# A change to a kernel

A Trainium2 kernel in raw Bass. Each change is traced through the code before it is run; then its result is given, and at the end why.

## The inputs

From the reference program:

~~~python
kernel_name = 'mk_gnn_preln_d1_gnn_r64_26ff06'
~~~

The reference program's inputs, by name, type and shape:

~~~text
x: float32 [100000, 64]
src: int32 [25000]
dst: int32 [25000]
edge_attr_4: float32 [25000, 4]
L0_gnn_deg_hist: float32 [11]
L0_gnn_weight: float32 [1, 64, 64]
L0_gnn_W_e: float32 [3, 64]
L0_gnn_b_e: float32 [64]
L0_gnn_W_pre: float32 [192, 64]
L0_gnn_b_pre: float32 [64]
L0_gnn_W_post: float32 [832, 64]
L0_gnn_b_post: float32 [64]
L0_gnn_W_ih: float32 [192, 64]
L0_gnn_W_hh: float32 [192, 64]
L0_gnn_b_ih: float32 [192]
L0_gnn_b_hh: float32 [192]
~~~

## The kernel

This version passes the check below. Parts that the changes do not touch are left out, as marked.

~~~python
import concourse.bass as bass
from concourse import mybir
from contextlib import ExitStack
NODES, C, EDGES = 100000, 64, 25000
P = 128
BLOCKS = 25
GROUPS = 32
ROWS = P * GROUPS
STRIDE = (NODES - ROWS) // (BLOCKS - 1)
CHUNKS = 4
GC = GROUPS // CHUNKS
TILES = 8
EB = P * TILES
HALF = EB // 2
TH = TILES // 2
ALL_TILES = BLOCKS * TILES
EDGES_PADDED = BLOCKS * EB
RC = EDGES_PADDED // P
OUT_OF_RANGE = 1 << 20
BIG = 1.5e38
EPS = 1e-5
PARTS = 3
AR = 5
# ... lines 24 to 29 stand in the diff
    def times(self, per, plus=0):
        c = per * self.off + plus
        return c if self.j is None else self.j * (2 * per) + c
    def pair(self, per):
        c = per * (self.off // 2 + 1)
        return c if self.j is None else self.j * per + c
    def next(self, n=1):
        return At(self.j, self.off + n)
    @property
    def par(self):
        return self.off % 2
def wait(e, sem, value):
# ... lines 42 to 49 stand in the diff
    with ctx:
        def sb(name, shape, dt=f32):
            return ctx.enter_context(nc.sbuf_tensor(name, shape, dt))
# ... lines 53 to 56 left out
        cnt_rows = nc.dram_tensor("cnt_rows", (P, RC), f32, kind="Internal").ap()
        keep_rows = nc.dram_tensor("keep_rows", (P, RC), bf16, kind="Internal").ap()
        attr_rows = nc.dram_tensor("attr_rows", (PARTS * AR, P, RC), bf16, kind="Internal").ap()
        wau_rows = nc.dram_tensor("wau_rows", (AR, PARTS, C), bf16, kind="Internal").ap()
        late_cell = nc.dram_tensor("late_cell", (BLOCKS, 1), i32, kind="Internal").ap()
        parked = nc.dram_tensor("parked", (BLOCKS, P, TILES * C), f32, kind="Internal").ap()
        bias_rows = nc.dram_tensor("bias_rows", (1, PARTS, 4 * C), bf16, kind="Internal").ap()
        GIDX = sb("GIDX", [P, ALL_TILES * 2], i32)
        SIDX = sb("SIDX", [P, ALL_TILES], i32)
        COEFS = sb("COEFS", [P, ALL_TILES, 4])
        ID = sb("ID", [P, P])
        DW = sb("DW", [P, 4, P])
        DB = sb("DB", [P, 4])
# ... lines 70 to 77 stand in the diff
        ATT = [sb(f"ATT{i}", [P, EB], bf16) for i in range(2)]
        X = [sb(f"X{i}", [P, GROUPS, C]) for i in range(2)]
        XN = [sb(f"XN{i}", [P, GROUPS, C]) for i in range(2)]
        OUT = sb("OUT", [P, GROUPS, C])
        SQ = sb("SQ", [P, GROUPS, C])
# ... lines 83 to 85 left out
        T = sb("T", [P, 512])
# ... lines 87 to 90 left out
        SUM = sb("SUM", [P, GROUPS + 2 * TILES])
        MEAN = sb("MEAN", [P, GROUPS + 2 * TILES])
# ... lines 93 to 107 left out
        S = sb("S", [P, EB])
# ... lines 109 to 121 left out
        SIX = [sb(f"SIX{i}", [P, TILES], i32) for i in range(2)]
        TIN = pb("TIN", [P, 512])
        TOUT = pb("TOUT", [P, 512])
        GATE = pb("GATE", [P, 4, 512])
# ... lines 126 to 146 stand in the diff
        CARRY = sb("CARRY", [1, P + 1])
        LAST = sb("LAST", [P, 1])
        CNT_R = sb("CNT_R", [P, RC])
        CNT_T = sb("CNT_T", [RC // 2, 2, P])
        AE = spare[:, 4 * RC:(4 + AR) * RC].rearrange("p (k c) -> p k c", k=AR)
# ... lines 152 to 175 stand in the diff
        DH = sb("DH", [P, 11])
        LDH = sb("LDH", [P, 11])
        AVG = sb("AVG", [P, 1])
        IAVG = sb("IAVG", [P, 1])
        LG = sb("LG", [P, ALL_TILES])
# ... lines 181 to 188 stand in the diff
            vt_done vt_copied qk_done qk_evac scan_done st_done ms_read v_ready std_ready
            t2_done t2_copied o_done od_done t3_done t3_copied g_done sig_g gru_u tanh_g mix_done res_done
            gathered0 gathered1 scattered0 scattered1 late_made late_saved late_loaded any_late park_loaded park_index park_done gather_index scatter_index count_seen""".split()
        q = {n: sem(n) for n in names}
        x_loaded, stored, att_loaded, gathered, scattered = (
            [q[n + "0"], q[n + "1"]] for n in ("x_loaded", "stored", "att_loaded", "gathered", "scattered"))
# ... lines 195 to 217 stand in the diff
            return ap.unsqueeze(len(ap.shape)).to_broadcast(list(ap.shape) + [n])
        E0 = GROUPS
# ... lines 220 to 247 stand in the diff
            for j in range(PARTS):
                for i in range(PARTS):
                    at = (j * PARTS + i) * AR
                    sp.dma_start(WAUG[at:at + AR, 0:C], wau_rows[:, j, :]).then_inc(q["split_loaded"], 16)
                    n += 1
            for a in range(2):
                sp.dma_start(SBIAS[0:PARTS, a, :], bias_rows[0, :, :]).then_inc(q["split_loaded"], 16)
# ... lines 255 to 258 left out
            def load_attributes(b):
                start = b.times(EB)
                start = start if isinstance(start, int) else sp.snap(start)
                wait(sp, q["qk_done"], b.next(-1).times(2))
                for j in range(PARTS):
                    sp.dma_start(ATT[b.par][j * PARTS * AR:(j + 1) * PARTS * AR, :], attr_flat[:, bass.ds(start, EB)])\
# ... lines 265 to 285 stand in the diff
                step(At(j, 3))
            step(At(None, BLOCKS - 1), more=False)
            sp.wait_ge(stored[0], At(None, BLOCKS - 1).pair(16))
            sp.sem_inc(q["blocks_final"], 1)
        @block.gpsimd
        def _(pool):
# ... lines 292 to 295 left out
            pool.memset(ONESB[:, :], 1.0)
            pool.memset(SELK[:, :], 0.0)
# ... lines 298 to 305 stand in the diff
            pool.iota(IDX[:, :], pattern=[[1, RC]], base=0, channel_multiplier=RC,
# ... lines 307 to 317 stand in the diff
            FIRST = 5
            def gather(b, part):
                if part == 0:
                    at = b.times(2 * TILES)
                    at = at if isinstance(at, int) else pool.snap(at)
                    pool.tensor_copy(IX[b.par][:, :], GIDX[:, bass.ds(at, 2 * TILES)]).then_inc(q["gather_index"], 1)
# ... lines 324 to 331 left out
                            bass.IndirectOffsetOnAxis(IX[b.par][:, 2 * t + w:2 * t + w + 1], 0),
                            bounds_check=bound, oob_is_err=False).then_inc(gathered[b.par], 16)
            def keep_x(b):
                pool.tensor_copy(XD[b.par][:, :, :], XG[b.par][:, :, 0, :]).then_inc(q["xd_kept"], 1)
            def centre_edges(b):
                seen(q["means_ready"], b.times(2, 1))
                wait_h = b.times(1)
                if not (isinstance(wait_h, int) and wait_h <= 0):
                    seen(q["h_kept"], wait_h)
                pool.tensor_tensor(EC[:, :, :, :].rearrange("p t w c -> p (t w) c"),
                                   XG[b.par][:, :, :, :].rearrange("p t w c -> p (t w) c"),
                                   spread(MEAN[:, E0:E1], C), ALU.subtract).then_inc(q["ec_ready"], 1)
            def centre_rows(b):
                seen(q["means_ready"], b.times(2, 2))
                wait_td = b.next(-1).times(CHUNKS)
                if not (isinstance(wait_td, int) and wait_td <= 0):
                    seen(q["td_done"], wait_td)
                pool.tensor_tensor(XN[b.par][:, :, :], X[b.par][:, :, :], spread(MEAN[:, 0:E0], C), ALU.subtract)\
                    .then_inc(q["xc_ready"], 1)
# ... lines 351 to 379 left out
            def step(i, rows=True, more=True, ends=True):
                if ends:
                    finish(i.next(-2))
                if more:
                    gather(i.next(2), 0)
                else:
                    keep_x(i)
                if rows:
                    centre_edges(i.next())
                    centre_rows(i.next())
                if ends:
                    scatter(i.next(-2))
                if more:
                    gather(i.next(2), 1)
            for b in range(2):
                for part in range(2):
                    gather(At(None, b), part)
                if b == 0:
                    centre_edges(At(None, 0))
# ... lines 399 to 404 stand in the diff
            step(At(None, BLOCKS - 3))
            step(At(None, BLOCKS - 2), more=False)
            finish(At(None, BLOCKS - 3))
# ... lines 408 to 413 left out
            for par in range(2):
                pool.wait_ge(scattered[par], 16 * TILES * ((BLOCKS + 1 - par) // 2))
# ... lines 416 to 431 left out
        def _(dve):
            done = [0]
            base = [At(None, 0), 0]
            def chained(ins):
                ins.then_inc(q["chain"], 1)
                done[0] += 1
            def settle():
                dve.wait_ge(q["chain"], base[0].times(PER_STEP, base[1] + done[0]))
            def link(ins):
                chained(ins)
                settle()
            made = {}
            def making(name, ins):
                chained(ins)
                made[name] = done[0]
# ... lines 447 to 562 stand in the diff
                making("sum_e", dve.tensor_reduce(SUM[:, E0:E1], xg, AX, ALU.add))
            def edge_means(b):
                after("sum_e")
                ts(MEAN[:, E0:E1], SUM[:, E0:E1], 1.0 / C, None, ALU.mult).then_inc(q["means_ready"], 1)
            def row_sums(b):
                dve.wait_ge(x_loaded[b.par], b.pair(16))
                making("sum", dve.tensor_reduce(SUM[:, 0:E0], X[b.par][:, :, :], AX, ALU.add))
            def row_means(b):
                after("sum")
                ts(MEAN[:, 0:E0], SUM[:, 0:E0], 1.0 / C, None, ALU.mult).then_inc(q["means_ready"], 1)
            def edge_squares(b):
                dve.wait_ge(q["squares"], b.times(2, 1))
                making("ssq_e", dve.tensor_reduce(SSQ[:, E0:E1], ESQ[:, :, :], AX, ALU.add))
            def row_squares(b):
                dve.wait_ge(q["squares"], b.times(2, 2))
                making("ssq", dve.tensor_reduce(SSQ[:, 0:E0], SQ[:, :, :], AX, ALU.add))
            def variance(b):
                after("ssq")
                ts(VAR[:, :], SSQ[:, :], 1.0 / C, EPS, ALU.mult, ALU.add).then_inc(q["var_ready"], 1)
            def rstd(b):
                dve.wait_ge(q["sd_ready"], b.times(1, 1))
                making("rstd", dve.reciprocal(RSTD[:, :], VAR[:, :]))
            def normalise(b):
                after("rstd")
                tt(XN[b.par][:, :, :], XN[b.par][:, :, :], spread(RSTD[:, 0:E0], C), ALU.mult).then_inc(q["xn_done"], 1)
            def coefficients(b):
                at = b.times(TILES)
                at = at if isinstance(at, int) else dve.snap(at)
                making("coef", ts(COEF[b.par][:, :, :], COEFS[:, bass.ds(at, TILES), :], 1.0, None, ALU.mult))
            def weights(b):
                after("coef")
                rs = RSTD[:, E0:E1].rearrange("p (t w) -> p t w", w=2)
                making("rw", tt(RW[:, :, :], rs, spread(COEF[b.par][:, :, 3], 2), ALU.mult))
            def weighted(b):
                after("rw")
                wait(dve, q["vt_done"], b.times(2))
                stt(V[:, :, :].rearrange("p t (w c) -> p t w c", w=2), EC[:, :, :, :], 0.0, spread(RW[:, :, :], C),
                    ALU.max, ALU.mult).then_inc(q["norm_done"], 1)
# ... lines 601 to 689 left out
            def step(i, new=True, old=True):
# ... lines 691 to 765 left out
                    edge_mix_less(p)
                mix_plus(i, 3)
# ... lines 768 to 785 stand in the diff
            base[:] = [At(None, 1), at_one - PER_STEP]
            step(At(None, 1))
# ... lines 788 to 807 left out
        def _(act):
            def act_on(out_, in_, func, **kw):
                return act.activation(out_, in_, func, **kw)
            act.wait_ge(q["setup_loaded"], SETUP_LOADS)
# ... lines 812 to 819 stand in the diff
                act_on(ESQ[:, :, :], EC[:, :, :, :].rearrange("p t w c -> p (t w) c"), ACT.Square)\
                    .then_inc(q["squares"], 1)
                act.wait_ge(q["xc_ready"], b.times(1, 1))
                act_on(SQ[:, :, :], XN[b.par][:, :, :], ACT.Square).then_inc(q["squares"], 1)
            def roots(i, new=True, cur=True):
                if cur:
                    act.wait_ge(q["v_ready"], i.times(1, 1))
                    act_on(MS[:, :, C:P], MS[:, :, C:P], ACT.Sqrt).then_inc(q["std_ready"], 1)
                if new:
                    b = i.next()
                    act.wait_ge(q["var_ready"], b.times(1, 1))
                    act_on(VAR[:, :], VAR[:, :], ACT.Sqrt).then_inc(q["sd_ready"], 1)
# ... lines 832 to 874 left out
            def step(i, new=True, old=True):
# ... lines 876 to 902 left out
                if new:
                    gates_rz(n, 0)
# ... lines 905 to 910 stand in the diff
            step(At(None, 0), old=False)
            step(At(None, 1))
            with act.Fori(0, (BLOCKS - 3) // 2) as j:
# ... lines 914 to 921 left out
        @block.tensor
        def _(pe):
# ... lines 924 to 953 stand in the diff
                for k in range(4):
                    g = GC * c + 2 * k
                    last = tr(TIN[:, P * k:P * k + P], XN[i.par][:, g:g + 2, :].rearrange("p g c -> p (g c)"), ID[:, :])
                last.then_inc(q["td_done"], 1)
            def gates(i, c, which=(0, 1, 2, 3)):
                pe.wait_ge(q["td_copied"], i.times(CHUNKS, c + 1))
                for g in which:
                    free = (q["sig_r"], q["sig_z"], q["t_u"], q["t_u"])[g]
                    wait(pe, free, i.times(CHUNKS, c))
                    mm(GATE[:, g, :], DW[:, g, :], HT[c % 2][:, :], start=True, stop=True).then_inc(q["gates_done"], 1)
# ... lines 964 to 1079 left out
def kernel(x, src, dst, edge_attr_4, L0_gnn_deg_hist, L0_gnn_weight, L0_gnn_W_e, L0_gnn_b_e, L0_gnn_W_pre, L0_gnn_b_pre,
# ... lines 1081 to 1084 left out
    x, src, dst, attr = (np.asarray(a) for a in (x, src, dst, edge_attr_4))
# ... lines 1086 to 1088 left out
    def by_tile(a):
        return a.reshape(ALL_TILES, P).T
    key = padded(dst, NODES)
    ends = np.full(1, NODES, dst.dtype), np.full(1, -1, dst.dtype)
    gidx = np.stack([by_tile(padded(dst, 0)), by_tile(padded(src, 0))], axis=2).reshape(P, 2 * ALL_TILES)
# ... lines 1094 to 1110 stand in the diff
    args = {k: nc.dram_tensor("in_" + k, v.shape, mybir.dt.from_np(v.dtype), kind="ExternalInput").ap()
            for k, v in arrays.items()}
    out = nc.dram_tensor("out", (NODES, C), mybir.dt.float32, kind="ExternalOutput").ap()
    gnn_kernel(nc, out=out, **args)
    r = run_bass_kernel_spmd(nc, [{"in_" + k: v for k, v in arrays.items()}], core_ids=[0])
    return r.results[0]["out"]
~~~

## The check

Each version is built for the chip and then run in the instruction-level simulator with its race detector on. The run must end, and the outputs must be finite and agree with the reference within bounds. A version can fail by a data race, a semaphore race, a deadlock, NaN or inf, wrong values, a read of memory that it has not written, or a refusal by the build. The simulator fills memory that was never written with NaN and refuses most reads of bytes that still belong to an earlier tile. The race detector takes semaphore waits and drains, with what follows from them, as order. Queue order serves between TensorE's matmuls and transposes, except in the row-tile case below; on another engine it does not order a compute instruction's write after an earlier compute instruction's read, whatever the distance. It also counts as data races, when nothing orders them, two engines on one PSUM bank and 32-partition quadrant, reads included; two matmuls from different row tiles of one tiling mode into one bank and quadrant; and two Pool instructions in which different Q7 cores both read or both write the same 16 partitions, the cores being counted from each operand's start partition. A wait on an engine's compute instruction covers its earlier compute instructions. Most reads of SBUF or PSUM bytes last written under another tensor's name are refused, padding included.

## Change 1, to the kernel above

~~~diff
--- before.py
+++ after.py
@@ -24,6 +24,15 @@
 KEEP_ROW = PARTS * PARTS * AR
 PER_STEP = 29
 assert STRIDE * (BLOCKS - 1) + ROWS == NODES and EDGES <= EDGES_PADDED
+ROW_PARTS = {"EW": ALL_TILES, "WIH2": 3 * C, "WHH2": 3 * C, "OW1": 3 * C, "OW2": 3 * C, "BIC": 3, "BHC": 3}
+CHANNEL_PARTS = {"WT2": 2 * C, "WPRE": 3 * C, "WP0": C, "STDW": 3 * C, "WIHD": 6 * C, "WET": 4, "BPC": 1}
+ROW_COLS, CHANNEL_COLS = sum(ROW_PARTS.values()), sum(CHANNEL_PARTS.values())
+def split_columns(tile, widths):
+    parts, start = {}, 0
+    for name, width in widths.items():
+        parts[name] = tile[:, start:start + width]
+        start += width
+    return parts
 class At:
     def __init__(self, j, off):
         self.j, self.off = j, off
@@ -42,8 +51,7 @@
     if isinstance(value, int) and value <= 0:
         return
     e.wait_ge(sem, value)
-def gnn_kernel(nc, x, gidx, key_l, next_l, key_r, prev_r, key_b, attr_r, ew_l, ident, w_t, w_pre, w_post,
-               wih_t, whh_t, we_t, b_pre, b_post, bih_c, bhh_c, bih_r, bhh_r, deg_hist, out):
+def gnn_kernel(nc, x, gidx, keys, key_b, attr_r, by_row, by_channel, biases, b_pre, deg_hist, ident, out):
     f32, bf16, i32 = mybir.dt.float32, mybir.dt.bfloat16, mybir.dt.int32
     ALU, ACT, AX = mybir.AluOpType, mybir.ActivationFunctionType, mybir.AxisListType.X
     ctx = ExitStack()
@@ -70,8 +78,11 @@
         QW = sb("QW", [P, P])
         WAUG = sb("WAUG", [P, P], bf16)
         SELK = sb("SELK", [P, P], bf16)
-        OW1 = sb("OW1", [P, 3 * C])
-        OW2 = sb("OW2", [P, 3 * C])
+        ROWP = sb("ROWP", [P, ROW_COLS])
+        parts = split_columns(ROWP, ROW_PARTS)
+        EW, WIH2, WHH2, BIC, BHC = (parts[n] for n in ("EW", "WIH2", "WHH2", "BIC", "BHC"))
+        OW1 = parts["OW1"]
+        OW2 = parts["OW2"]
         SW = sb("SW", [P, 4 * C])
         SBIAS = sb("SBIAS", [P, 2, 4 * C], bf16)
         ONESB = sb("ONESB", [P, P], bf16)
@@ -126,21 +137,18 @@
         EP = pb("EP", [P, EB])
         EPT = EP[:, :].rearrange("p (t c) -> p t c", c=2 * C)
         EPW = EP[:, :].rearrange("p (t c) -> p t c", c=4 * C)
-        KL = sb("KL", [P, ALL_TILES], i32)
-        NL = sb("NL", [P, ALL_TILES], i32)
-        KR = sb("KR", [P, RC], i32)
-        PR = sb("PR", [P, RC], i32)
+        KEYS = sb("KEYS", [P, 4, RC], i32)
+        KL, NL, KR, PR = (KEYS[:, k, :] for k in range(4))
         spare = XN[1][:, :, :].rearrange("p g c -> p (g c)")
         AR_IN = spare[:, 0:4 * RC].rearrange("p (k c) -> p k c", k=4)
-        EW = sb("EW", [P, ALL_TILES])
         W0 = sb("W0", [P, ALL_TILES])
         W1 = sb("W1", [P, ALL_TILES])
         W2 = sb("W2", [P, ALL_TILES])
         LATE = sb("LATE", [1, BLOCKS + 1], i32)
         LATEC = sb("LATEC", [BLOCKS, 4])
         LATEI = sb("LATEI", [BLOCKS, 1], i32)
-        KB = SQ[0:BLOCKS, :, :].rearrange("p g c -> p (g c)")[:, 0:EB].bitcast(i32)
-        KBF = SQ[0:BLOCKS, :, :].rearrange("p g c -> p (g c)")[:, EB:2 * EB]
+        unused = OUT[0:BLOCKS, :, :].rearrange("p g c -> p (g c)")
+        KB, KBF = unused[:, 0:EB].bitcast(i32), unused[:, EB:2 * EB]
         IDX = sb("IDX", [P, RC])
         KEEP = sb("KEEP", [P, RC], bf16)
         LOC = sb("LOC", [P, RC])
@@ -152,24 +160,19 @@
         APART = X[1][:, :, :].rearrange("p g c -> p (g c)").bitcast(bf16)[:, 0:PARTS * AR * RC]\
             .rearrange("p (i k c) -> p i k c", i=PARTS, k=AR)
         ONE = sb("ONE", [P, 1])
-        ZERO1 = sb("ZERO1", [P, 1])
-        WT2 = sb("WT2", [C, 2, C])
-        WPRE = sb("WPRE", [C, 3, C])
-        WP0 = sb("WP0", [C, C])
-        STDW = sb("STDW", [C, 3, C])
-        WIHD = sb("WIHD", [C, 3, 2, C])
-        WIH2 = sb("WIH2", [P, 3 * C])
-        WHH2 = sb("WHH2", [P, 3 * C])
-        WET = sb("WET", [C, 4])
+        CHP = sb("CHP", [C, CHANNEL_COLS])
+        parts = split_columns(CHP, CHANNEL_PARTS)
+        WT2 = parts["WT2"].rearrange("k (a c) -> k a c", c=C)
+        WPRE = parts["WPRE"].rearrange("k (a c) -> k a c", c=C)
+        STDW = parts["STDW"].rearrange("k (a c) -> k a c", c=C)
+        WIHD = parts["WIHD"].rearrange("k (g a c) -> k g a c", g=3, c=C)
+        WP0, WET, BPC = parts["WP0"], parts["WET"], parts["BPC"]
         WAU = sb("WAU", [AR, C])
         WAUR = sb("WAUR", [AR, C])
         WAUP = sb("WAUP", [AR, PARTS, C], bf16)
-        BPC = sb("BPC", [C, 1])
         BV = sb("BV", [C, 1])
-        BIC = sb("BIC", [P, 3])
-        BHC = sb("BHC", [P, 3])
-        BIR = sb("BIR", [1, 3 * C])
-        BHR = sb("BHR", [1, 3 * C])
+        BIHH = sb("BIHH", [1, 6 * C])
+        BIR, BHR = BIHH[:, 0:3 * C], BIHH[:, 3 * C:6 * C]
         BROW = sb("BROW", [1, 4 * C])
         BRES = sb("BRES", [1, 4 * C])
         BPART = sb("BPART", [1, PARTS, 4 * C], bf16)
@@ -181,8 +184,8 @@
         ILG = sb("ILG", [P, ALL_TILES])
         NOEDGE = sb("NOEDGE", [P, 8])
         M1D = sb("M1D", [C, 2, C])
-        names = """setup_loaded ident_loaded zeroed flags_made iota_made logs_ready split_saved split_loaded
-            prep prep_ready cnt_saved cnt_loaded chain chain_act tables_ready
+        names = """index_loaded setup_loaded ident_loaded zeroed flags_made iota_made logs_ready split_saved split_loaded
+            prep prep_ready cnt_saved cnt_loaded weights_ready chain chain_act tables_ready
             x_loaded0 x_loaded1 stored0 stored1 blocks_final att_loaded0 att_loaded1
             td_done td_copied gates_done sig_r sig_z t_u tanh_d y_ready to_done out_done
             means_ready xc_ready ec_ready squares var_ready sd_ready xn_done norm_done h_kept xd_kept
@@ -195,23 +198,9 @@
         def rows(t, start):
             return t[bass.ds(start, ROWS), :].rearrange("(p g) c -> p g c", p=P)
         loads = [
-            (KR[:, :], key_r), (PR[:, :], prev_r), (AR_IN[:, :, :], attr_r), (KL[:, :], key_l), (NL[:, :], next_l),
-            (KB, key_b), (GIDX[:, :], gidx), (EW[:, :], ew_l), (DH[:, :], deg_hist.partition_broadcast(P)),
-            (WT2[:, 0, :], w_t), (WT2[:, 1, :], w_t),
-            (WPRE[:, :, :], w_pre.rearrange("(a k) c -> k a c", k=C)), (WP0[:, :], w_post[0:C, :]),
-            (WIH2[0:C, :], wih_t), (WIH2[C:P, :], wih_t), (WHH2[0:C, :], whh_t), (WHH2[C:P, :], whh_t),
-            (WIHD[:, :, 0, :], wih_t.rearrange("k (g c) -> k g c", c=C)),
-            (WIHD[:, :, 1, :], wih_t.rearrange("k (g c) -> k g c", c=C)),
-            (WET[:, :], we_t), (WAU[AR - 1:AR, :], b_pre), (BPC[:, :], b_post),
-            (BIC[0:C, :], bih_c), (BIC[C:P, :], bih_c), (BHC[0:C, :], bhh_c), (BHC[C:P, :], bhh_c),
-            (BIR[:, :], bih_r), (BHR[:, :], bhh_r),
+            (CHP[:, :], by_channel), (ROWP[:, :], by_row), (DH[:, :], deg_hist.partition_broadcast(P)),
+            (BIHH[:, :], biases), (WAU[AR - 1:AR, :], b_pre), (KEYS[:, :, :], keys), (AR_IN[:, :, :], attr_r), (KB, key_b),
         ]
-        for k in range(3):
-            base = C + 4 * C * k
-            cols = slice(C * k, C * k + C)
-            loads += [(OW1[0:C, cols], w_post[base:base + C, :]), (OW1[C:P, cols], w_post[base + 3 * C:base + 4 * C, :]),
-                      (OW2[0:C, cols], w_post[base + 2 * C:base + 3 * C, :]), (OW2[C:P, cols], w_post[base + C:base + 2 * C, :]),
-                      (STDW[:, k, :], w_post[base + 3 * C:base + 4 * C, :])]
         SETUP_LOADS = 16 * len(loads)
         block = ctx.enter_context(nc.Block())
         def spread(ap, n):
@@ -220,28 +209,20 @@
         E1 = GROUPS + 2 * TILES
         @block.sync
         def _(sp):
+            sp.dma_start(GIDX[:, :], gidx).then_inc(q["index_loaded"], 16)
+            sp.dma_start(X[0][:, :, :], rows(x, 0)).then_inc(x_loaded[0], 16)
             sp.dma_start(ID[:, :], ident).then_inc(q["ident_loaded"], 16)
             for to, of in loads:
                 sp.dma_start(to, of).then_inc(q["setup_loaded"], 16)
-            sp.dma_start(X[0][:, :, :], rows(x, 0)).then_inc(x_loaded[0], 16)
             sp.wait_ge(q["flags_made"], 1)
+            sp.dma_start(wau_rows, WAUP[:, :, :]).then_inc(q["split_saved"], 16)
+            sp.wait_ge(q["flags_made"], 2)
+            sp.dma_start(bias_rows, BPART[:, :, :]).then_inc(q["split_saved"], 16)
+            sp.wait_ge(q["flags_made"], 3)
             sp.dma_start(keep_rows, KEEP[:, :]).then_inc(q["split_saved"], 16)
-            sp.wait_ge(q["flags_made"], 2)
+            sp.wait_ge(q["flags_made"], 4)
             sp.dma_start(attr_rows.rearrange("k p c -> p k c"), APART[:, :, :, :].rearrange("p i k c -> p (i k) c"))\
                 .then_inc(q["split_saved"], 16)
-            sp.wait_ge(q["flags_made"], 3)
-            sp.dma_start(cnt_rows, CNT_R[:, :]).then_inc(q["cnt_saved"], 16)
-            sp.wait_ge(q["cnt_saved"], 16)
-            counts = cnt_rows.rearrange("p c -> (p c)").rearrange("(a t p) -> t a p", a=2, p=P)
-            sp.dma_start(CNT_T[:, :, :], counts).then_inc(q["cnt_loaded"], 16)
-            sp.wait_ge(q["late_made"], 1)
-            sp.dma_start(late_cell, LATEI[:, :]).then_inc(q["late_saved"], 16)
-            sp.wait_ge(q["late_saved"], 16)
-            sp.dma_start(LATE[0:1, 0:BLOCKS], late_cell.rearrange("b a -> a b")).then_inc(q["late_loaded"], 16)
-            sp.wait_ge(q["flags_made"], 4)
-            sp.dma_start(wau_rows, WAUP[:, :, :]).then_inc(q["split_saved"], 16)
-            sp.wait_ge(q["flags_made"], 5)
-            sp.dma_start(bias_rows, BPART[:, :, :]).then_inc(q["split_saved"], 16)
             sp.wait_ge(q["split_saved"], 64)
             sp.wait_ge(q["zeroed"], 1)
             n = 0
@@ -265,21 +246,33 @@
                         .then_inc(att_loaded[b.par], 16)
                 sp.dma_start(ATT[b.par][KEEP_ROW:KEEP_ROW + 1, :], keep_flat[:, bass.ds(start, EB)])\
                     .then_inc(att_loaded[b.par], 16)
-            load_attributes(At(None, 0))
+            def load_next(i):
+                then = i.next().times(STRIDE)
+                then = then if isinstance(then, int) else sp.snap(then)
+                sp.dma_start(X[1 - i.par][:, :, :], rows(x, then)).then_inc(x_loaded[1 - i.par], 16)
+                load_attributes(i.next())
             def step(i, more=True):
                 here = i.times(STRIDE)
                 here = here if isinstance(here, int) else sp.snap(here)
                 if more:
-                    then = i.next().times(STRIDE)
-                    then = then if isinstance(then, int) else sp.snap(then)
-                    sp.dma_start(X[1 - i.par][:, :, :], rows(x, then)).then_inc(x_loaded[1 - i.par], 16)
-                    load_attributes(i.next())
+                    load_next(i)
                 if i.j is not None or i.off > 0:
                     sp.wait_ge(stored[1 - i.par], i.next(-1).pair(16))
                     sp.sem_inc(q["blocks_final"], 1)
                 sp.wait_ge(q["out_done"], i.times(CHUNKS, CHUNKS))
                 sp.dma_start(rows(out, here), OUT[:, :, :]).then_inc(stored[i.par], 16)
-            step(At(None, 0))
+            load_attributes(At(None, 0))
+            load_next(At(None, 0))
+            sp.wait_ge(q["flags_made"], 5)
+            sp.dma_start(cnt_rows, CNT_R[:, :]).then_inc(q["cnt_saved"], 16)
+            sp.wait_ge(q["cnt_saved"], 16)
+            counts = cnt_rows.rearrange("p c -> (p c)").rearrange("(a t p) -> t a p", a=2, p=P)
+            sp.dma_start(CNT_T[:, :, :], counts).then_inc(q["cnt_loaded"], 16)
+            sp.wait_ge(q["late_made"], 1)
+            sp.dma_start(late_cell, LATEI[:, :]).then_inc(q["late_saved"], 16)
+            sp.wait_ge(q["late_saved"], 16)
+            sp.dma_start(LATE[0:1, 0:BLOCKS], late_cell.rearrange("b a -> a b")).then_inc(q["late_loaded"], 16)
+            step(At(None, 0), more=False)
             step(At(None, 1))
             with sp.Fori(0, (BLOCKS - 3) // 2) as j:
                 step(At(j, 2))
@@ -298,8 +291,7 @@
             pool.memset(DW[:, :, :], 0.0)
             pool.memset(SW[:, :], 0.0)
             pool.memset(CARRY[:, :], 0.0)
-            pool.memset(ONE[:, :], 1.0)
-            pool.memset(ZERO1[:, :], 0.0).then_inc(q["zeroed"], 1)
+            pool.memset(ONE[:, :], 1.0).then_inc(q["zeroed"], 1)
             pool.wait_ge(q["zeroed"], 1)
             pool.affine_select(out=SELK[:, :], in_=SELK[:, :], compare_op=ALU.not_equal, fill=1.0, base=-KEEP_ROW,
                                pattern=[[0, P]], channel_multiplier=1)
@@ -307,11 +299,8 @@
                       allow_small_or_imprecise_dtypes=True)
             pool.iota(LATEC[:, 1:2], pattern=[[1, 1]], base=2 * STRIDE, channel_multiplier=STRIDE,
                       allow_small_or_imprecise_dtypes=True).then_inc(q["iota_made"], 1)
-            pool.wait_ge(q["setup_loaded"], SETUP_LOADS)
-            pool.wait_ge(q["tables_ready"], 1)
-            pool.wait_ge(q["any_late"], 1)
+            pool.wait_ge(q["index_loaded"], 16)
             bound = pool.to_reg(NODES - 1)
-            any_late = pool.value_load(LATE[0:1, BLOCKS:BLOCKS + 1], min_val=0, max_val=1)
             def seen(sem, count):
                 wait(pool, sem, count)
                 pool.sem_inc(q["count_seen"], 1)
@@ -399,6 +388,9 @@
                     centre_rows(At(None, 0))
             step(At(None, 0), ends=False)
             step(At(None, 1), ends=False)
+            pool.wait_ge(q["tables_ready"], 1)
+            pool.wait_ge(q["any_late"], 1)
+            any_late = pool.value_load(LATE[0:1, BLOCKS:BLOCKS + 1], min_val=0, max_val=1)
             with pool.Fori(0, (BLOCKS - 5) // 2) as j:
                 step(At(j, 2))
                 step(At(j, 3))
@@ -447,116 +439,6 @@
             def after(name):
                 dve.wait_ge(q["chain"], base[0].times(PER_STEP, base[1] + made[name]))
             tt, ts, stt, copy = dve.tensor_tensor, dve.tensor_scalar, dve.scalar_tensor_tensor, dve.tensor_copy
-            dve.wait_ge(q["setup_loaded"], SETUP_LOADS)
-            dve.wait_ge(q["iota_made"], 1)
-            copy(W2[:, :], KR[:, :])
-            link(copy(LOC[:, :], PR[:, :]))
-            link(tt(W2[:, :], W2[:, :], LOC[:, :], ALU.is_equal))
-            copy(KEEP[:, :], W2[:, :]).then_inc(q["flags_made"], 1)
-            ew_r = AR_IN[:, 3, :]
-            for k in range(3):
-                tt(AE[:, k, :], AR_IN[:, k, :], ew_r, ALU.mult)
-            copy(AE[:, 3, :], ew_r)
-            link(dve.memset(AE[:, 4, :], 1.0))
-            for i in range(PARTS):
-                link(copy(APART[:, i, :, :], AE[:, :, :]))
-                if i < PARTS - 1:
-                    link(tt(AE[:, :, :], AE[:, :, :], APART[:, i, :, :], ALU.subtract))
-            dve.sem_inc(q["flags_made"], 1)
-            link(tt(W2[:, :], W2[:, :], IDX[:, :], ALU.mult))
-            link(tt(W2[:, :], IDX[:, :], W2[:, :], ALU.subtract))
-            link(dve.tensor_tensor_scan(LOC[:, :], W2[:, :], W2[:, :], 0.0, ALU.max, ALU.max))
-            copy(LAST[:, :], LOC[:, RC - 1:RC]).then_inc(q["prep_ready"], 1)
-            dve.wait_ge(q["prep"], 1)
-            link(copy(LG[0:1, 0:P], GATE[0:1, 0, 0:P]))
-            link(dve.tensor_tensor_scan(CARRY[:, 1:P + 1], LG[0:1, 0:P], LG[0:1, 0:P], 0.0, ALU.max, ALU.max))
-            dve.sem_inc(q["prep_ready"], 1)
-            dve.wait_ge(q["prep"], 2)
-            link(copy(LAST[:, :], TIN[:, 0:1]))
-            link(stt(W2[:, :], LOC[:, :], LAST[:, 0:1], IDX[:, :], ALU.max, ALU.subtract))
-            ts(CNT_R[:, :], W2[:, :], -1.0, 1.0, ALU.mult, ALU.add).then_inc(q["flags_made"], 1)
-            copy(W0[:, :], KL[:, :])
-            link(copy(W1[:, :], NL[:, :]))
-            link(tt(W1[:, :], W0[:, :], W1[:, :], ALU.is_equal))
-            link(stt(W1[:, :], W1[:, :], float(OUT_OF_RANGE), W0[:, :], ALU.mult, ALU.add))
-            link(copy(SIDX[:, :], W1[:, :]))
-            link(copy(KBF, KB))
-            link(dve.tensor_reduce(LATEC[:, 0:1], KBF, AX, ALU.max))
-            link(tt(LATEC[:, 2:3], LATEC[:, 0:1], LATEC[:, 1:2], ALU.is_ge))
-            copy(LATEI[:, :], LATEC[:, 2:3]).then_inc(q["late_made"], 1)
-            dve.wait_ge(q["late_loaded"], 16)
-            dve.tensor_reduce(LATE[:, BLOCKS:BLOCKS + 1], LATE[:, 0:BLOCKS - 3], AX, ALU.max).then_inc(q["any_late"], 1)
-            dve.wait_ge(q["prep"], 3)
-            copy(QW[0:C, 0:C], GATE[0:C, 1, 0:C])
-            ts(QW[0:C, C:P], GATE[0:C, 1, 0:C], -1.0, None, ALU.mult)
-            copy(QW[C:P, 0:C], GATE[C:P, 1, C:P])
-            ts(QW[C:P, C:P], GATE[C:P, 1, C:P], -1.0, None, ALU.mult)
-            copy(M1D[:, 0, :], GATE[0:C, 2, 0:C])
-            copy(M1D[:, 1, :], GATE[0:C, 2, 0:C])
-            copy(WAU[0:4, :], GATE[0:4, 3, 0:C])
-            ts(OW2[C:P, :], OW2[C:P, :], -1.0, None, ALU.mult)
-            tt(BIC[:, 0:2], BIC[:, 0:2], BHC[:, 0:2], ALU.add)
-            tt(BROW[:, 0:2 * C], BIR[:, 0:2 * C], BHR[:, 0:2 * C], ALU.add)
-            copy(BROW[:, 2 * C:3 * C], BHR[:, 2 * C:3 * C])
-            link(copy(BROW[:, 3 * C:4 * C], BIR[:, 2 * C:3 * C]))
-            tt(BROW[:, 0:2 * C], BROW[:, 0:2 * C], EP[0:1, 0:2 * C], ALU.add)
-            tt(BROW[:, 3 * C:4 * C], BROW[:, 3 * C:4 * C], EP[0:1, 2 * C:3 * C], ALU.add)
-            dve.wait_ge(q["logs_ready"], 1)
-            link(dve.tensor_reduce(AVG[:, :], LDH[:, :], AX, ALU.add))
-            link(ts(AVG[:, :], AVG[:, :], 1.0 / 11, None, ALU.mult))
-            dve.reciprocal(IAVG[:, :], AVG[:, :])
-            link(dve.reciprocal(NOEDGE[:, 4:5], NOEDGE[:, 3:4]))
-            tt(NOEDGE[:, 1:2], NOEDGE[:, 3:4], IAVG[:, :], ALU.mult)
-            link(tt(NOEDGE[:, 2:3], NOEDGE[:, 4:5], AVG[:, :], ALU.mult))
-            link(tt(NOEDGE[:, 2:3], NOEDGE[:, 2:3], NOEDGE[:, 1:2], ALU.mult))
-            link(ts(NOEDGE[:, 1:3], NOEDGE[:, 1:3], EPS ** 0.5, None, ALU.mult))
-            link(dve.memset(NOEDGE[:, 0:1], EPS ** 0.5))
-            dve.sem_inc(q["prep_ready"], 1)
-            for i in range(PARTS):
-                link(copy(WAUP[:, i, :], WAU[:, :] if i == 0 else WAUR[:, :]))
-                if i < PARTS - 1:
-                    link(tt(WAUR[:, :], WAU[:, :] if i == 0 else WAUR[:, :], WAUP[:, i, :], ALU.subtract))
-            dve.sem_inc(q["flags_made"], 1)
-            for i in range(PARTS):
-                link(copy(BPART[:, i, :], BROW[:, :] if i == 0 else BRES[:, :]))
-                if i < PARTS - 1:
-                    link(tt(BRES[:, :], BROW[:, :] if i == 0 else BRES[:, :], BPART[:, i, :], ALU.subtract))
-            dve.sem_inc(q["flags_made"], 1)
-            dve.wait_ge(q["prep"], 4)
-            link(tt(BV[:, :], TOUT[0:C, 0:1], BPC[:, :], ALU.add))
-            dve.sem_inc(q["prep_ready"], 1)
-            for g in range(2):
-                for h in range(2):
-                    r = slice(C * h, C * h + C)
-                    tt(DW[r, g, r], TIN[r, C * g:C * g + C], WHH2[r, C * g:C * g + C], ALU.add)
-                copy(SW[C:P, C * g:C * g + C], WIH2[C:P, C * g:C * g + C])
-                tt(SW[0:C, C * g:C * g + C], TIN[0:C, C * g:C * g + C], WHH2[0:C, C * g:C * g + C], ALU.add)
-            for h in range(2):
-                r = slice(C * h, C * h + C)
-                copy(DW[r, 2, r], WHH2[r, 2 * C:3 * C])
-                copy(DW[r, 3, r], TIN[r, 2 * C:3 * C])
-            copy(SW[0:C, 2 * C:3 * C], WHH2[0:C, 2 * C:3 * C])
-            copy(SW[0:C, 3 * C:4 * C], TIN[0:C, 2 * C:3 * C])
-            link(copy(SW[C:P, 3 * C:4 * C], WIH2[C:P, 2 * C:3 * C]))
-            dve.wait_ge(q["prep"], 5)
-            tt(DB[:, 0:2], EP[:, 0:2], BIC[:, 0:2], ALU.add)
-            copy(DB[:, 2:3], BHC[:, 2:3])
-            link(tt(DB[:, 3:4], EP[:, 2:3], BIC[:, 2:3], ALU.add))
-            dve.wait_ge(q["split_loaded"], 16 * 11)
-            link(copy(WAUG[:, C:P], WAUG[:, 0:C]))
-            link(ts(WAUG[:, C:P], WAUG[:, 0:C], -1.0, None, ALU.mult))
-            dve.wait_ge(q["prep"], 6)
-            copy(W0[:, 0:RC // 2], GATE[:, 0, 0:RC // 2])
-            link(copy(W0[:, RC // 2:RC], GATE[:, 0, P:P + RC // 2]))
-            dve.sem_inc(q["prep_ready"], 1)
-            copy(COEFS[:, :, 3], EW[:, :])
-            dve.reciprocal(COEFS[:, :, 0], W0[:, :])
-            dve.wait_ge(q["logs_ready"], 2)
-            dve.reciprocal(ILG[:, :], LG[:, :])
-            link(ts(COEFS[:, :, 1], LG[:, :], IAVG[:, 0:1], None, ALU.mult))
-            link(ts(ILG[:, :], ILG[:, :], AVG[:, 0:1], None, ALU.mult))
-            link(tt(COEFS[:, :, 2], ILG[:, :], COEFS[:, :, 1], ALU.mult))
-            dve.sem_inc(q["tables_ready"], 1)
             def edge_sums(b):
                 dve.wait_ge(gathered[b.par], b.pair(16 * 2 * TILES))
                 xg = XG[b.par][:, :, :, :].rearrange("p t w c -> p (t w) c")
@@ -768,18 +650,130 @@
                 if old:
                     edge_mix_times(p)
                     edge_mix_plus(p)
-            edge_sums(At(None, 0))
-            edge_means(At(None, 0))
-            row_sums(At(None, 0))
-            row_means(At(None, 0))
-            edge_squares(At(None, 0))
-            row_squares(At(None, 0))
-            variance(At(None, 0))
-            rstd(At(None, 0))
-            normalise(At(None, 0))
-            coefficients(At(None, 0))
-            weights(At(None, 0))
-            weighted(At(None, 0))
+            b0 = At(None, 0)
+            row_sums(b0)
+            row_means(b0)
+            dve.wait_ge(q["setup_loaded"], SETUP_LOADS)
+            dve.wait_ge(q["prep"], 1)
+            copy(QW[0:C, 0:C], GATE[0:C, 1, 0:C])
+            ts(QW[0:C, C:P], GATE[0:C, 1, 0:C], -1.0, None, ALU.mult)
+            copy(QW[C:P, 0:C], GATE[C:P, 1, C:P])
+            ts(QW[C:P, C:P], GATE[C:P, 1, C:P], -1.0, None, ALU.mult)
+            copy(M1D[:, 0, :], GATE[0:C, 2, 0:C])
+            copy(M1D[:, 1, :], GATE[0:C, 2, 0:C])
+            copy(WAU[0:4, :], GATE[0:4, 3, 0:C])
+            tt(BROW[:, 0:2 * C], BIR[:, 0:2 * C], BHR[:, 0:2 * C], ALU.add)
+            copy(BROW[:, 2 * C:3 * C], BHR[:, 2 * C:3 * C])
+            link(copy(BROW[:, 3 * C:4 * C], BIR[:, 2 * C:3 * C]))
+            tt(BROW[:, 0:2 * C], BROW[:, 0:2 * C], EP[0:1, 0:2 * C], ALU.add)
+            tt(BROW[:, 3 * C:4 * C], BROW[:, 3 * C:4 * C], EP[0:1, 2 * C:3 * C], ALU.add)
+            dve.wait_ge(q["logs_ready"], 1)
+            link(dve.tensor_reduce(AVG[:, :], LDH[:, :], AX, ALU.add))
+            link(ts(AVG[:, :], AVG[:, :], 1.0 / 11, None, ALU.mult))
+            dve.reciprocal(IAVG[:, :], AVG[:, :])
+            link(dve.reciprocal(NOEDGE[:, 4:5], NOEDGE[:, 3:4]))
+            tt(NOEDGE[:, 1:2], NOEDGE[:, 3:4], IAVG[:, :], ALU.mult)
+            link(tt(NOEDGE[:, 2:3], NOEDGE[:, 4:5], AVG[:, :], ALU.mult))
+            link(tt(NOEDGE[:, 2:3], NOEDGE[:, 2:3], NOEDGE[:, 1:2], ALU.mult))
+            link(ts(NOEDGE[:, 1:3], NOEDGE[:, 1:3], EPS ** 0.5, None, ALU.mult))
+            link(dve.memset(NOEDGE[:, 0:1], EPS ** 0.5))
+            dve.sem_inc(q["prep_ready"], 1)
+            for i in range(PARTS):
+                link(copy(WAUP[:, i, :], WAU[:, :] if i == 0 else WAUR[:, :]))
+                if i < PARTS - 1:
+                    link(tt(WAUR[:, :], WAU[:, :] if i == 0 else WAUR[:, :], WAUP[:, i, :], ALU.subtract))
+            dve.sem_inc(q["flags_made"], 1)
+            for i in range(PARTS):
+                link(copy(BPART[:, i, :], BROW[:, :] if i == 0 else BRES[:, :]))
+                if i < PARTS - 1:
+                    link(tt(BRES[:, :], BROW[:, :] if i == 0 else BRES[:, :], BPART[:, i, :], ALU.subtract))
+            dve.sem_inc(q["flags_made"], 1)
+            dve.wait_ge(q["iota_made"], 1)
+            copy(W2[:, :], KR[:, :])
+            link(copy(LOC[:, :], PR[:, :]))
+            link(tt(W2[:, :], W2[:, :], LOC[:, :], ALU.is_equal))
+            copy(KEEP[:, :], W2[:, :]).then_inc(q["flags_made"], 1)
+            ew_r = AR_IN[:, 3, :]
+            for k in range(3):
+                tt(AE[:, k, :], AR_IN[:, k, :], ew_r, ALU.mult)
+            copy(AE[:, 3, :], ew_r)
+            link(dve.memset(AE[:, 4, :], 1.0))
+            for i in range(PARTS):
+                link(copy(APART[:, i, :, :], AE[:, :, :]))
+                if i < PARTS - 1:
+                    link(tt(AE[:, :, :], AE[:, :, :], APART[:, i, :, :], ALU.subtract))
+            dve.sem_inc(q["flags_made"], 1)
+            dve.wait_ge(q["prep"], 2)
+            link(tt(BV[:, :], TOUT[0:C, 0:1], BPC[:, :], ALU.add))
+            dve.sem_inc(q["prep_ready"], 1)
+            for g in range(2):
+                for h in range(2):
+                    r = slice(C * h, C * h + C)
+                    tt(DW[r, g, r], TIN[r, C * g:C * g + C], WHH2[r, C * g:C * g + C], ALU.add)
+                copy(SW[C:P, C * g:C * g + C], WIH2[C:P, C * g:C * g + C])
+                tt(SW[0:C, C * g:C * g + C], TIN[0:C, C * g:C * g + C], WHH2[0:C, C * g:C * g + C], ALU.add)
+            for h in range(2):
+                r = slice(C * h, C * h + C)
+                copy(DW[r, 2, r], WHH2[r, 2 * C:3 * C])
+                copy(DW[r, 3, r], TIN[r, 2 * C:3 * C])
+            copy(SW[0:C, 2 * C:3 * C], WHH2[0:C, 2 * C:3 * C])
+            copy(SW[0:C, 3 * C:4 * C], TIN[0:C, 2 * C:3 * C])
+            copy(SW[C:P, 3 * C:4 * C], WIH2[C:P, 2 * C:3 * C])
+            ts(OW2[C:P, :], OW2[C:P, :], -1.0, None, ALU.mult)
+            link(tt(BIC[:, 0:2], BIC[:, 0:2], BHC[:, 0:2], ALU.add))
+            link(tt(W2[:, :], W2[:, :], IDX[:, :], ALU.mult))
+            link(tt(W2[:, :], IDX[:, :], W2[:, :], ALU.subtract))
+            link(dve.tensor_tensor_scan(LOC[:, :], W2[:, :], W2[:, :], 0.0, ALU.max, ALU.max))
+            copy(LAST[:, :], LOC[:, RC - 1:RC]).then_inc(q["prep_ready"], 1)
+            dve.wait_ge(q["prep"], 3)
+            tt(DB[:, 0:2], EP[:, 0:2], BIC[:, 0:2], ALU.add)
+            copy(DB[:, 2:3], BHC[:, 2:3])
+            link(tt(DB[:, 3:4], EP[:, 2:3], BIC[:, 2:3], ALU.add))
+            dve.sem_inc(q["weights_ready"], 1)
+            dve.wait_ge(q["prep"], 4)
+            link(copy(LG[0:1, 0:P], GATE[0:1, 0, 0:P]))
+            link(dve.tensor_tensor_scan(CARRY[:, 1:P + 1], LG[0:1, 0:P], LG[0:1, 0:P], 0.0, ALU.max, ALU.max))
+            dve.sem_inc(q["prep_ready"], 1)
+            edge_sums(b0)
+            edge_means(b0)
+            dve.wait_ge(q["prep"], 5)
+            link(copy(LAST[:, :], TIN[:, 0:1]))
+            link(stt(W2[:, :], LOC[:, :], LAST[:, 0:1], IDX[:, :], ALU.max, ALU.subtract))
+            ts(CNT_R[:, :], W2[:, :], -1.0, 1.0, ALU.mult, ALU.add).then_inc(q["flags_made"], 1)
+            copy(W0[:, :], KL[:, :])
+            link(copy(W1[:, :], NL[:, :]))
+            link(tt(W1[:, :], W0[:, :], W1[:, :], ALU.is_equal))
+            link(stt(W1[:, :], W1[:, :], float(OUT_OF_RANGE), W0[:, :], ALU.mult, ALU.add))
+            link(copy(SIDX[:, :], W1[:, :]))
+            link(copy(KBF, KB))
+            link(dve.tensor_reduce(LATEC[:, 0:1], KBF, AX, ALU.max))
+            link(tt(LATEC[:, 2:3], LATEC[:, 0:1], LATEC[:, 1:2], ALU.is_ge))
+            copy(LATEI[:, :], LATEC[:, 2:3]).then_inc(q["late_made"], 1)
+            edge_squares(b0)
+            row_squares(b0)
+            variance(b0)
+            rstd(b0)
+            normalise(b0)
+            dve.wait_ge(q["split_loaded"], 16 * 11)
+            link(copy(WAUG[:, C:P], WAUG[:, 0:C]))
+            link(ts(WAUG[:, C:P], WAUG[:, 0:C], -1.0, None, ALU.mult))
+            dve.wait_ge(q["prep"], 6)
+            copy(W0[:, 0:RC // 2], GATE[:, 0, 0:RC // 2])
+            link(copy(W0[:, RC // 2:RC], GATE[:, 0, P:P + RC // 2]))
+            dve.sem_inc(q["prep_ready"], 1)
+            copy(COEFS[:, :, 3], EW[:, :])
+            dve.reciprocal(COEFS[:, :, 0], W0[:, :])
+            dve.wait_ge(q["logs_ready"], 2)
+            dve.reciprocal(ILG[:, :], LG[:, :])
+            link(ts(COEFS[:, :, 1], LG[:, :], IAVG[:, 0:1], None, ALU.mult))
+            link(ts(ILG[:, :], ILG[:, :], AVG[:, 0:1], None, ALU.mult))
+            link(tt(COEFS[:, :, 2], ILG[:, :], COEFS[:, :, 1], ALU.mult))
+            dve.sem_inc(q["tables_ready"], 1)
+            coefficients(b0)
+            weights(b0)
+            weighted(b0)
+            dve.wait_ge(q["late_loaded"], 16)
+            dve.tensor_reduce(LATE[:, BLOCKS:BLOCKS + 1], LATE[:, 0:BLOCKS - 3], AX, ALU.max).then_inc(q["any_late"], 1)
             base[1] = done[0]
             step(At(None, 0), old=False)
             at_one = base[1] + done[0]
@@ -812,8 +806,6 @@
             act.wait_ge(q["zeroed"], 1)
             act_on(LDH[:, :], DH[:, :], ACT.Ln, bias=ONE[:, 0:1])
             act_on(NOEDGE[:, 3:4], ONE[:, :], ACT.Ln, bias=ONE[:, 0:1]).then_inc(q["logs_ready"], 1)
-            act.wait_ge(q["prep_ready"], 5)
-            act_on(LG[:, :], W0[:, :], ACT.Ln, bias=ONE[:, 0:1]).then_inc(q["logs_ready"], 1)
             def squares(b):
                 act.wait_ge(q["ec_ready"], b.times(1, 1))
                 wait(act, q["var_ready"], b.times(1))
@@ -905,6 +897,8 @@
                     take_v(n)
             squares(At(None, 0))
             roots(At(None, -1), cur=False)
+            act.wait_ge(q["prep_ready"], 5)
+            act_on(LG[:, :], W0[:, :], ACT.Ln, bias=ONE[:, 0:1]).then_inc(q["logs_ready"], 1)
             take_h(At(None, 0), 0)
             gates_rz(At(None, 0), 0)
             take_v(At(None, 0))
@@ -924,30 +918,30 @@
             mm, tr = pe.matmul, pe.transpose
             pe.wait_ge(q["ident_loaded"], 16)
             pe.wait_ge(q["setup_loaded"], SETUP_LOADS)
-            pe.wait_ge(q["prep_ready"], 1)
-            mm(GATE[0:1, 0, 0:P], LAST[:, :], ID[:, :], start=True, stop=True).then_inc(q["prep"], 1)
             pe.wait_ge(q["zeroed"], 1)
-            pe.wait_ge(q["prep_ready"], 2)
-            mm(TIN[:, 0:1], CARRY[0:1, 0:P], ONE[0:1, 0:1], start=True, stop=True).then_inc(q["prep"], 1)
             mm(GATE[:, 1, 0:P], WT2[:, :, :].rearrange("k a c -> k (a c)"),
                WPRE[:, 0:2, :].rearrange("k a c -> k (a c)"), start=True, stop=True)
             mm(GATE[0:C, 2, 0:C], WP0[:, :], WT2[:, 0, :], start=True, stop=True)
             mm(GATE[0:4, 3, 0:C], WET[:, :], WPRE[:, 2, :], start=True, stop=True)
             mm(EP[0:1, 0:3 * C], BPC[:, :], WIH2[0:C, :], start=True, stop=True).then_inc(q["prep"], 1)
-            pe.wait_ge(q["prep_ready"], 3)
+            pe.wait_ge(q["prep_ready"], 1)
             mm(TIN[:, 0:3 * C], M1D[:, :, :].rearrange("k a c -> k (a c)"), WIH2[0:C, :], start=True, stop=True)
             for k in range(3):
                 last = mm(TOUT[0:C, 0:1], STDW[:, k, :], NOEDGE[0:C, k:k + 1], start=k == 0, stop=k == 2)
             last.then_inc(q["prep"], 1)
-            pe.wait_ge(q["prep_ready"], 4)
+            pe.wait_ge(q["prep_ready"], 2)
             for g in range(3):
                 last = mm(EP[:, g:g + 1], WIHD[:, g, :, :].rearrange("k a c -> k (a c)"), BV[:, :], start=True, stop=True)
             last.then_inc(q["prep"], 1)
+            pe.wait_ge(q["prep_ready"], 3)
+            mm(GATE[0:1, 0, 0:P], LAST[:, :], ID[:, :], start=True, stop=True).then_inc(q["prep"], 1)
+            pe.wait_ge(q["prep_ready"], 4)
+            mm(TIN[:, 0:1], CARRY[0:1, 0:P], ONE[0:1, 0:1], start=True, stop=True).then_inc(q["prep"], 1)
             pe.wait_ge(q["cnt_loaded"], 16)
             half = RC // 2
             tr(GATE[:, 0, 0:half], CNT_T[:, 0, :], ID[0:half, 0:half])
             tr(GATE[:, 0, P:P + half], CNT_T[:, 1, :], ID[0:half, 0:half]).then_inc(q["prep"], 1)
-            pe.wait_ge(q["tables_ready"], 1)
+            pe.wait_ge(q["weights_ready"], 1)
             def rows_in(i, c):
                 pe.wait_ge(q["xn_done"], i.times(1, 1))
                 wait(pe, q["td_copied"], i.times(CHUNKS, c))
@@ -1094,17 +1088,29 @@
     attr = padded(attr, 0)
     w_ih, w_hh = np.asarray(L0_gnn_W_ih), np.asarray(L0_gnn_W_hh)
     b_ih, b_hh = np.asarray(L0_gnn_b_ih), np.asarray(L0_gnn_b_hh)
+    w_t, w_pre, w_post = np.asarray(L0_gnn_weight)[0].T, np.asarray(L0_gnn_W_pre), np.asarray(L0_gnn_W_post)
+    we_t = np.concatenate([np.asarray(L0_gnn_W_e), np.asarray(L0_gnn_b_e)[None]]).T
+    def twice(a):
+        return np.concatenate([a, a])
+    aggregates = w_post[C:].reshape(3, 4, C, C)
+    def stacked(upper, lower):
+        return np.concatenate([np.concatenate(list(aggregates[:, a]), axis=1) for a in (upper, lower)])
+    by_row = {"EW": by_tile(attr[:, 3]), "WIH2": twice(w_ih.T), "WHH2": twice(w_hh.T), "OW1": stacked(0, 3),
+              "OW2": stacked(2, 1), "BIC": twice(b_ih.reshape(3, C).T), "BHC": twice(b_hh.reshape(3, C).T)}
+    gates = w_ih.T.reshape(C, 3, 1, C)
+    by_channel = {"WT2": np.concatenate([w_t, w_t], axis=1), "WPRE": np.concatenate(list(w_pre.reshape(3, C, C)), axis=1),
+                  "WP0": w_post[0:C], "STDW": np.concatenate(list(aggregates[:, 3]), axis=1),
+                  "WIHD": np.concatenate([gates, gates], axis=2).reshape(C, 6 * C), "WET": we_t,
+                  "BPC": np.asarray(L0_gnn_b_post)[:, None]}
+    along = key.reshape(P, RC), np.concatenate([ends[1], key[:-1]]).reshape(P, RC)
     arrays = {
-        "x": x, "gidx": gidx, "key_l": by_tile(key), "next_l": by_tile(np.concatenate([key[1:], ends[0]])),
-        "key_r": key.reshape(P, RC), "prev_r": np.concatenate([ends[1], key[:-1]]).reshape(P, RC),
+        "x": x, "gidx": gidx,
+        "keys": np.stack([by_tile(key), by_tile(np.concatenate([key[1:], ends[0]])), along[0], along[1]], axis=1),
         "key_b": key.reshape(BLOCKS, EB), "attr_r": attr.T.reshape(4, P, RC).transpose(1, 0, 2),
-        "ew_l": by_tile(attr[:, 3]), "ident": np.eye(P, dtype=np.float32),
-        "w_t": np.asarray(L0_gnn_weight)[0].T, "w_pre": np.asarray(L0_gnn_W_pre), "w_post": np.asarray(L0_gnn_W_post),
-        "wih_t": w_ih.T, "whh_t": w_hh.T,
-        "we_t": np.concatenate([np.asarray(L0_gnn_W_e), np.asarray(L0_gnn_b_e)[None]]).T,
-        "b_pre": np.asarray(L0_gnn_b_pre)[None], "b_post": np.asarray(L0_gnn_b_post)[:, None],
-        "bih_c": b_ih.reshape(3, C).T, "bhh_c": b_hh.reshape(3, C).T, "bih_r": b_ih[None], "bhh_r": b_hh[None],
-        "deg_hist": np.asarray(L0_gnn_deg_hist),
+        "by_row": np.concatenate([by_row[n] for n in ROW_PARTS], axis=1),
+        "by_channel": np.concatenate([by_channel[n] for n in CHANNEL_PARTS], axis=1),
+        "biases": np.concatenate([b_ih, b_hh])[None], "b_pre": np.asarray(L0_gnn_b_pre)[None],
+        "deg_hist": np.asarray(L0_gnn_deg_hist), "ident": np.eye(P, dtype=np.float32),
     }
     arrays = {k: np.ascontiguousarray(v) for k, v in arrays.items()}
     nc = bacc.Bacc("TRN2", target_bir_lowering=False, num_devices=1)
~~~

### Trace

1. Hunks in order.
- Constants: `ROW_PARTS`, `CHANNEL_PARTS` and `split_columns` are added, with a new argument list.
- Tiles: ROWP, KEYS, CHP and BIHH replace many small ones. KB and KBF move from SQ to OUT. ZERO1 goes.
- Semaphores: `index_loaded` and `weights_ready` are new.
- SP: GIDX and X[0] load first; `flags_made` is renumbered; `load_next(At(None, 0))` loads X[1] before the count round trip.
- Pool: waits for `index_loaded`, not for `setup_loaded`, `tables_ready` and `any_late`, before gathering; `tables_ready`, `any_late` and the value load move after step 1.
- DVE: setup is interleaved with block 0, with `row_sums` and `row_means` first and `edge_sums` and `edge_means` much later.
- ACT: the Ln of W0 into LG moves after `roots`.
- PE: prep matmuls are reordered and end on `weights_ready`.
- Host: arrays are packed.

2. Packed shapes. ROW_COLS is 200 + 4·192 + 6 = 974; `by_row` concatenates in ROW_PARTS order, each part with 128 rows. CHP is 128 + 192 + 64 + 192 + 384 + 4 + 1 = 965 columns on 64 rows. RC = 25600/128 = 200 = ALL_TILES, so `[P, 4, RC]` holds all four keys in the order KL, NL, KR, PR, as the stack gives. OW1 uses aggregates (0, 3) and OW2 (2, 1), matching the removed loads at base, +3C, +2C, +C. The shapes agree.

3. `flags_made` order. DVE raises it after WAUP (1), BPART (2), KEEP (3), APART (4) and CNT_R (5). SP waits 1, 2, 3, 4 for those four saves, then 5 for `cnt_rows`. Each number meets its own buffer.

4. Does the early `load_next(At(None, 0))` overwrite APART, which lives in X[1]? The save of APART is one of four saves counted by `split_saved`, and `sp.wait_ge(q["split_saved"], 64)` stands before it. The last DVE reads of APART are linked before `flags_made` 4. That line closes the X[1] reuse.

5. `prep` and `prep_ready` counts. PE: EP gives prep 1; `prep_ready` 1 (NOEDGE, M1D) leads to TIN and TOUT, prep 2; `prep_ready` 2 (BV) to EP, prep 3; 3 (LAST) to GATE, prep 4; 4 (CARRY) to TIN, prep 5; `cnt_loaded` to the transposes, prep 6. DVE waits 1 to 6 in that order. ACT waits `prep_ready` 5 only after `squares` and `roots`, whose `var_ready` DVE produces before its prep 6 wait. No cycle appears.

6. `means_ready` in the prologue. The consumers are numbered:
`seen(q["means_ready"], b.times(2, 1))` in `centre_edges`, and `b.times(2, 2)` in `centre_rows`. For b = 0 these are 1 and 2. So count 1 must mean that the edge means are written. The old DVE prologue was `edge_sums`, `edge_means`, `row_sums`, `row_means`: 1 edge, 2 row.
The new one starts `row_sums(b0)`, `row_means(b0)`, and `row_means` ends with `.then_inc(q["means_ready"], 1)`. Now count 1 comes from MEAN[:, 0:32], and `edge_means(b0)` raises it to 2 only after the prep 4 stage. Does Pool's prologue swap its order too? The printed loop issues `gather(At(None, b), part)` for both parts, then `centre_edges(At(None, 0))`, then, as the hunk's first context line shows, `centre_rows(At(None, 0))`. That order is unchanged.

7. What then orders `centre_edges(0)`? Its `h_kept` wait is `b.times(1)` = 0 and is skipped. It has no wait on `gathered[0]` of its own; formerly that order followed through `edge_sums`, which does `dve.wait_ge(gathered[b.par], b.pair(16 * 2 * TILES))`, 256 for block 0. With count 1 coming from `row_means`, which waits only on `x_loaded[0]`, neither fact carries over. Pool therefore reads XG[0] while the 16 gathers may still be landing, and reads MEAN[:, 32:48] without order against the DVE write in `edge_means`.

8. Could queue order rescue it? The gathers are issued from Pool itself, but issue is not completion: the Trainium skill's DMA page says the ordering an author has is the full completion semaphore. And DVE's write of MEAN's edge columns is on another engine, so only a semaphore could order it; `means_ready` at 1 does not. Both pairs are unordered on every schedule.

9. Which moment does it show? GIDX and X[0] load first, so `means_ready` 1 comes early. Pool spends its time issuing 16 gathers. DVE meanwhile has dozens of linked setup operations, several PE round trips and the wide AE passes before `edge_means`. Quite likely Pool reads MEAN[:, 32:48] before anything wrote it. That part depends on timing; if Pool were slower, the values would be right. The missing order does not depend on timing.

10. Remaining places. `centre_rows(0)` waits 2, now the edge means, with row means earlier on the same DVE queue; a wait on the later instruction covers the earlier. KB in OUT: its DVE reads are linked before `late_made`, and OUT's first result comes far later. PE's `weights_ready` follows QW, DW, SW, OW2 and DB, whose links cover them, but comes before WAUG's negation; the PE lines that use WAUG are left out, so that order is not settled here. `any_late` is raised before `step(At(None, 0))` on DVE and follows SP's round trip, so Pool's moved wait can be met.

11. Weighing. The certain fault is the swapped producers of `means_ready`: Pool's first `centre_edges` passes on the row increment and touches XG[0] and MEAN[:, 32:48] unordered with the gather DMAs and with DVE. A read of unwritten MEAN columns is the likely companion but depends on schedule. The forecast is a failure reported as a data race, with the unwritten read next.

Verdict before the run: it fails with a data race (chance of passing: 4 in 100).

### Result

The version failed with a data race.

~~~text
RaceCondition: Single-core race (core 0)
READ(XG0) without proper synchronization with prior op WRITE(XG0) that updates gathered0 to 16, but this READ only waited on gathered0 >= 0. The prior op is SDMA packets on SWDGE queue 0 (qPoolDynamic) engines 0,1,2,3,4,5,6,7,8,9,10,11,12,13,14,15 (#0 on engine 0).
Prior Instruction I-218 :  PL DMACopy out=[dt.float32@XG0_set:[[1024, 128], [1, 64]]] in=[dt.float32@in_x_set:[[64, 100000], [1, 64]], dt.int32@IX0_set:[[16, 128], [1, 1]], R[Pool_val_99999_213]] queue=qPoolDynamic mode=Copy oob_is_err=False cce_op=AluOpType.bypass single_packet=False ant_dge_precooked=False  update:S[gathered0]+=16
Current Instruction I-236 :  PL TensorTensor out=[dt.float32@EC_set:[[1024, 128], [1, 1024]]] in=[dt.float32@XG0_set:[[1024, 128], [1, 1024]], dt.float32@MEAN_set+32:[[48, 128], [1, 16], [0, 64]]] op=AluOpType.subtract  update:S[ec_ready]++1
~~~

## Trying a fix

Steps 6 and 7 found it. I-236, `centre_edges(At(None, 0))`, reads XG0 with `gathered0` waited to 0, unordered with gather I-218, which raises it to 16. In block 0 the edge means are `means_ready` 2; the first Pool consumer must wait for that count.

~~~diff
--- before.py
+++ after.py
@@ -324,5 +324,5 @@
                 pool.tensor_copy(XD[b.par][:, :, :], XG[b.par][:, :, 0, :]).then_inc(q["xd_kept"], 1)
             def centre_edges(b):
-                seen(q["means_ready"], b.times(2, 1))
+                seen(q["means_ready"], 2 if b.j is None and b.off == 0 else b.times(2, 1))
                 wait_h = b.times(1)
                 if not (isinstance(wait_h, int) and wait_h <= 0):
~~~

Count 2 comes from `edge_means(b0)`, behind the DVE wait for `gathered[0]` at 256, so XG0 and MEAN's edge columns are both ordered. `centre_rows` at 2 stays valid, and later blocks keep their counts. Pool now waits through the prep 4 stage, but none of the printed DVE, PE and SP work before it needs Pool beyond `zeroed`, `iota_made` and the gathers, so no cycle appears. The main risk is a hidden race around PE's earlier `weights_ready` start. Chance of passing: 77 in 100.

The patched version passed the check.

The pass confirms the cause: with count 2 required in block 0, Pool's first edge centring follows the gathers and the edge means, though the patched version was not run on a chip. This cures the fault with no more order than that read needs. Only `centre_edges(At(None, 0))` is held back: `centre_rows(At(None, 0))` waits for count 2 in change 1 as well, so it and the gathers of block 1, which Pool issues after it, already stood behind the prep 4 stage.

## Why change 1 failed

A counting semaphore names no producer: where a compute instruction supplies count 1, a wait for that count inherits this instruction, the earlier compute instructions on its engine, and what these have waited for. Before the change that was `edge_means`, issued behind the wait in `edge_sums`, so the count implied gathered rows and written edge means.

A chip would be exposed too: the Trainium skill's DMA page says gathered data is known to have landed only once the full semaphore count has arrived, and that sharing a queue does not order it. Pool could read stale XG and unwritten MEAN columns. Not run on a chip.

The trace in hindsight. Steps 6 and 7 decided it, and both hold. The message names the first of the two pairs in step 7. The MEAN[:, 32:48] pair is not named; the same patched line orders it.

Step 9's unwritten read is a guess about timing that the run does not show. Step 10's WAUG doubt rested on left-out lines; the patched version passes with those lines unchanged.

To carry over. When a change reorders two producers that raise one counting semaphore, check for each waiter which producer now supplies its count, and which earlier waits came along only through the old one.
